# A change to a kernel

A Trainium2 kernel in Tile for eight cores. Each change is traced through the code before it is run; then its result is given, and at the end why.

## The inputs

From the reference program:

~~~python
kernel_name = 'mk_sandwich_d1_jaxref_r8_afd374'
~~~

The reference program's inputs, by name, type and shape, before any split over the cores:

~~~text
L0_attn_hidden: bfloat16 [8, 1024, 128]
L0_attn_w_norm_in: bfloat16 [128]
L0_attn_w_in_proj: bfloat16 [128, 1544]
L0_attn_conv_w: bfloat16 [256, 1, 4]
L0_attn_conv_b: bfloat16 [256]
L0_attn_w_dt: bfloat16 [8, 256]
L0_attn_b_dt: bfloat16 [256]
L0_attn_A_log: bfloat16 [8]
L0_attn_D: bfloat16 [8]
L0_attn_w_norm_out: bfloat16 [256]
L0_attn_w_out_proj: bfloat16 [256, 128]
L0_ffn_Wg: bfloat16 [128, 8]
L0_ffn_W1: bfloat16 [8, 128, 256]
L0_ffn_b1: bfloat16 [8, 256]
L0_ffn_W2: bfloat16 [8, 256, 128]
L0_ffn_b2: bfloat16 [8, 128]
~~~

## The kernel

This version passes the check below.

~~~python
import numpy as np
import concourse.bass as bass
import concourse.tile as tile
from concourse import mybir
F32 = mybir.dt.float32
F16 = mybir.dt.float16
BF16 = mybir.dt.bfloat16
ALU = mybir.AluOpType
ACT = mybir.ActivationFunctionType
AXX = mybir.AxisListType.X
EPS_RMS = float(np.finfo(np.float32).eps)
EPS_LN = 1e-5
RSD = 128 ** -0.5
NT = 8
GROUPS = ((0, 1), (2, 3), (4, 5), (6,), (7,))
NF = 2
WARM = 12
SCAN_W = 1.0
FFN_W = 0.0
HOP = 0.12
SAME = 0.09
FILL = 20.0
ORDER = [
    33, 40, 42, 58, 59, 60, 61, 62, 63, 64, 65, 66, 67, 45, 41, 52, 53, 386, 46, 49, 44, 50, 43, 1, 68, 2, 74, 72,
    70, 75, 51, 56, 47, 48, 0, 76, 71, 73, 77, 143, 5, 6, 88, 78, 13, 9, 14, 10, 90, 86, 79, 80, 91, 81, 7, 8,
    3, 4, 54, 92, 109, 89, 87, 93, 108, 94, 83, 82, 84, 23, 11, 17, 25, 24, 12, 120, 69, 116, 95, 85, 102, 110, 96, 117,
    97, 126, 118, 18, 26, 121, 124, 127, 99, 98, 101, 15, 16, 55, 112, 144, 115, 114, 113, 29, 27, 30, 28, 153, 152, 103, 119, 100,
    130, 122, 128, 125, 159, 163, 132, 123, 129, 164, 21, 104, 22, 19, 31, 20, 32, 38, 39, 34, 35, 36, 37, 160, 161, 272, 273, 133,
    131, 276, 136, 138, 282, 277, 134, 111, 57, 135, 162, 137, 139, 157, 280, 173, 146, 283, 145, 281, 278, 169, 165, 140, 279, 141, 170, 106,
    147, 158, 187, 228, 206, 250, 142, 188, 189, 166, 176, 167, 185, 174, 179, 186, 177, 180, 168, 175, 178, 181, 171, 190, 288, 192, 194, 191,
    172, 195, 105, 193, 198, 286, 199, 274, 200, 107, 196, 197, 207, 229, 208, 230, 251, 252, 287, 275, 209, 221, 213, 210, 214, 211, 156, 240,
    218, 302, 324, 222, 217, 148, 212, 257, 201, 215, 235, 150, 216, 182, 258, 289, 290, 236, 183, 219, 220, 284, 231, 237, 202, 204, 223, 232,
    285, 203, 253, 254, 184, 238, 149, 239, 233, 241, 242, 205, 262, 224, 303, 304, 234, 225, 294, 243, 154, 244, 226, 300, 301, 309, 259, 265,
    368, 346, 314, 261, 325, 326, 387, 260, 266, 245, 310, 227, 295, 331, 332, 255, 246, 388, 389, 263, 151, 247, 264, 313, 256, 291, 267, 390,
    392, 296, 391, 292, 393, 268, 369, 347, 370, 348, 394, 395, 248, 305, 311, 315, 269, 316, 293, 312, 428, 396, 398, 335, 429, 270, 271, 306,
    249, 339, 327, 317, 318, 307, 329, 340, 430, 336, 337, 375, 397, 399, 328, 400, 401, 433, 431, 434, 432, 435, 402, 353, 333, 308, 319, 376,
    404, 338, 330, 334, 403, 405, 349, 406, 371, 412, 350, 341, 320, 436, 439, 437, 414, 413, 415, 440, 438, 342, 416, 417, 418, 419, 420, 322,
    377, 344, 351, 323, 321, 343, 378, 469, 357, 423, 155, 441, 442, 443, 445, 421, 373, 352, 422, 372, 345, 444, 354, 446, 447, 361, 471, 453,
    355, 374, 470, 472, 473, 474, 454, 455, 475, 358, 407, 476, 477, 448, 362, 456, 297, 359, 356, 457, 298, 360, 458, 459, 460, 478, 480, 461,
    363, 462, 364, 366, 299, 379, 380, 565, 381, 479, 481, 424, 425, 426, 427, 463, 465, 466, 467, 468, 365, 510, 482, 483, 486, 367, 487, 484,
    485, 488, 512, 580, 382, 581, 494, 384, 584, 511, 566, 567, 383, 513, 495, 496, 514, 385, 497, 498, 573, 570, 500, 499, 537, 501, 502, 574,
    575, 587, 577, 408, 409, 449, 450, 568, 571, 569, 503, 504, 464, 505, 515, 538, 489, 516, 578, 582, 572, 539, 576, 588, 579, 585, 591, 583,
    586, 540, 517, 589, 590, 609, 541, 592, 518, 519, 623, 616, 542, 613, 610, 520, 593, 624, 617, 608, 627, 611, 543, 594, 596, 595, 614, 544,
    597, 618, 521, 598, 628, 630, 522, 545, 599, 612, 620, 621, 615, 546, 506, 507, 508, 509, 410, 411, 625, 634, 631, 632, 619, 527, 622, 547,
    626, 629, 528, 529, 548, 554, 652, 530, 635, 602, 531, 555, 556, 532, 600, 533, 666, 659, 536, 549, 633, 653, 656, 636, 654, 663, 651, 660,
    657, 661, 639, 637, 638, 557, 603, 640, 641, 601, 673, 604, 451, 452, 670, 655, 664, 534, 535, 559, 560, 561, 658, 667, 668, 662, 677, 674,
    665, 671, 703, 642, 643, 645, 646, 644, 647, 564, 678, 675, 704, 669, 695, 523, 524, 696, 490, 491, 492, 493, 525, 526, 550, 551, 552, 558,
    672, 676, 562, 563, 679, 708, 722, 697, 694, 730, 700, 705, 709, 698, 701, 605, 553, 648, 606, 680, 682, 681, 683, 684, 723, 731, 685, 686,
    687, 688, 689, 690, 607, 706, 699, 727, 702, 724, 707, 710, 732, 728, 725, 733, 735, 736, 721, 726, 729, 734, 737, 711, 712, 713, 714, 715,
    716, 717, 738, 739, 740, 741, 742, 743, 649, 691, 650, 744, 692, 718, 745, 693, 719, 720, 746, 747,
]
PICK = [
    0, 0, 0, 0, 0, 0, 0, 0, 0, 0, 0, 0, 0, 0, 0, 0, 0, 0, 0, 0, 0, 0, 0, 0, 0, 0, 0, 0, 0, 0, 0, 0, 0, 0, 0, 0, 0, 0, 0, 0, 0, 0, 0, 0, 0, 0, 0, 0,
    0, 0, 0, 0, 0, 0, 0, 0, 0, 0, 0, 0, 0, 0, 0, 0, 0, 0, 0, 0, 0, 0, 0, 0, 0, 0, 0, 0, 0, 0, 0, 0, 0, 0, 1, 1, 1, 0, 0, 0, 0, 0, 0, 0, 0, 0, 0, 0,
    0, 0, 0, 0, 1, 0, 0, 0, 0, 0, 0, 0, 0, 0, 0, 0, 0, 0, 0, 0, 0, 1, 0, 0, 0, 0, 0, 1, 0, 1, 0, 1, 0, 1, 0, 0, 0, 0, 0, 0, 0, 0, 0, 0, 0, 0, 0, 0,
    0, 0, 0, 0, 0, 0, 0, 0, 0, 0, 1, 0, 0, 0, 0, 0, 0, 0, 0, 0, 1, 0, 0, 0, 1, 0, 1, 0, 0, 0, 0, 0, 0, 0, 0, 0, 0, 0, 0, 0, 0, 0, 0, 0, 0, 0, 0, 0,
    0, 0, 0, 0, 0, 0, 0, 0, 1, 0, 0, 0, 0, 0, 0, 0, 0, 0, 0, 0, 0, 0, 0, 0, 0, 0, 0, 0, 0, 0, 0, 0, 0, 0, 0, 0, 0, 0, 0, 0, 0, 0, 0, 0, 0, 0, 0, 1,
    0, 0, 0, 0, 0, 0, 0, 0, 0, 0, 0, 0, 0, 0, 0, 0, 0, 0, 0, 0, 0, 1, 1, 0, 0, 0, 0, 0, 0, 0, 0, 0, 0, 1, 0, 0, 0, 1, 0, 1, 0, 1, 0, 1, 0, 0, 0, 0,
    0, 0, 0, 0, 0, 0, 0, 0, 0, 0, 0, 0, 0, 0, 0, 0, 0, 0, 0, 0, 0, 0, 0, 0, 0, 1, 0, 0, 0, 0, 0, 0, 0, 0, 0, 0, 0, 0, 0, 0, 0, 0, 0, 0, 0, 0, 0, 1,
    0, 0, 0, 0, 0, 0, 0, 0, 0, 0, 0, 0, 0, 0, 0, 0, 0, 0, 0, 0, 0, 1, 0, 0, 0, 0, 0, 0, 0, 0, 0, 0, 0, 0, 0, 0, 0, 0, 0, 0, 0, 0, 0, 0, 0, 0, 0, 0,
    0, 1, 0, 0, 0, 0, 0, 0, 0, 0, 1, 0, 0, 0, 0, 0, 1, 0, 2, 0, 1, 0, 0, 0, 0, 0, 0, 0, 0, 0, 0, 0, 0, 0, 0, 0, 0, 0, 0, 0, 0, 0, 0, 0, 0, 0, 0, 0,
    0, 0, 0, 1, 0, 0, 0, 0, 0, 1, 0, 2, 0, 2, 0, 0, 0, 0, 0, 0, 0, 0, 0, 0, 0, 0, 0, 0, 0, 0, 0, 0, 0, 0, 0, 0, 0, 0, 0, 0, 0, 0, 0, 0, 1, 0, 0, 0,
    0, 0, 1, 0, 1, 0, 0, 0, 0, 0, 0, 0, 0, 0, 0, 0, 0, 0, 0, 0, 0, 0, 0, 0, 1, 0, 0, 0, 0, 0, 0, 0, 0, 0, 0, 0, 0, 0, 0, 0, 0, 1, 0, 0, 0, 0, 0, 0,
    0, 0, 0, 0, 0, 0, 0, 0, 0, 0, 0, 0, 0, 0, 0, 0, 0, 0, 0, 0, 0, 0, 0, 0, 0, 0, 0, 0, 0, 0, 0, 0, 0, 0, 0, 1, 0, 0, 1, 0, 0, 0, 0, 0, 0, 0, 0, 1,
    0, 0, 0, 0, 0, 0, 0, 0, 0, 1, 0, 1, 0, 0, 0, 0, 0, 0, 0, 0, 0, 0, 0, 0, 0, 1, 0, 0, 0, 0, 0, 0, 0, 0, 0, 0, 0, 0, 0, 0, 0, 0, 0, 0, 0, 1, 0, 0,
    0, 0, 0, 0, 1, 0, 1, 0, 0, 0, 0, 0, 0, 0, 0, 0, 0, 0, 0, 0, 1, 0, 1, 0, 0, 0, 0, 0, 0, 0, 0, 0, 0, 0, 0, 1, 0, 0, 0, 0, 0, 0, 0, 0, 1, 0, 0, 0,
    0, 1, 0, 0, 0, 0, 0, 0, 0, 0, 0, 0, 0, 0, 0, 1, 0, 0, 0, 0, 0, 0, 0, 0, 0, 0, 0, 0, 0, 0, 0, 0, 0, 0, 0, 0, 0, 0, 0, 0, 0, 0, 0, 0, 1, 0, 0, 0,
    0, 0, 0, 0, 0, 0, 0, 0, 0, 0, 0, 0, 0, 0, 0, 0, 0, 0, 0, 0, 0, 0, 0, 0, 0, 0, 0, 0,
]
SLOT = [
    0, 2, 2, 1, 3, 1, 3, 0, 2, 5, 2, 4, 5, 3, 1, 1, 3, 4, 4, 3, 5, 4, 2, 1, 5, 4, 0, 3, 2, 1, 1, 5, 3, 2, 4, 5, 5, 1, 3, 1, 5, 4, 2, 0, 0, 0, 0, 5,
    5, 1, 5, 1, 3, 1, 0, 4, 1, 0, 3, 0, 2, 3, 0, 4, 2, 4, 3, 3, 1, 4, 2, 5, 2, 1, 4, 3, 4, 4, 5, 5, 4, 2, 3, 0, 0, 5, 5, 0, 5, 2, 2, 2, 1, 1, 3, 3,
    3, 1, 0, 1, 1, 5, 4, 0, 0, 3, 4, 5, 5, 0, 4, 2, 2, 3, 0, 3, 1, 4, 0, 5, 2, 0, 5, 1, 4, 0, 3, 5, 2, 1, 3, 0, 0, 3, 0, 3, 5, 3, 1, 0, 5, 1, 5, 5,
    2, 3, 4, 0, 0, 3, 1, 3, 1, 4, 3,
]
def input_shard_spec():
    return {"L0_attn_hidden": (("core_a", "core_b", "hbm"), None, None)}
class Buf:
    def __init__(self, pool):
        self.pool, self.left, self.slot = pool, 0, None
class Op:
    pass
class Plan:
    def __init__(self, pools):
        self.ops, self.writer, self.readers, self.base = [], {}, {}, 0.0
        self.free = {k: [(0.0, t) for t in v] for k, v in pools.items()}
    def buf(self, pool):
        return Buf(pool)
    def op(self, eng, cost, fn, r=(), w=(), after=(), lat=HOP, prio=0.0, at=0.0, alt=()):
        o = Op()
        o.i, o.lat, o.prio, o.at = len(self.ops), lat, prio + self.base, at
        o.opts = [(eng, cost, fn), *alt]
        deps = set(after)
        for k in r:
            if k in self.writer:
                deps.add(self.writer[k])
        for k in w:
            if k in self.writer:
                deps.add(self.writer[k])
            deps.update(self.readers.get(k, ()))
        for k in r:
            self.readers.setdefault(k, []).append(o)
        for k in w:
            self.writer[k] = o
            self.readers[k] = []
        o.bufs = []
        for k in (*r, *w):
            b = k[0] if isinstance(k, tuple) else k
            if isinstance(b, Buf) and b not in o.bufs:
                o.bufs.append(b)
                b.left += 1
        deps.discard(o)
        o.deps, o.succ = deps, []
        for d in deps:
            d.succ.append(o)
        self.ops.append(o)
        return o
    def run(self):
        bufs = []
        for o in self.ops:
            for b in o.bufs:
                if b.slot is None:
                    b.slot = self.free[b.pool][SLOT[len(bufs)]][1]
                    bufs.append(b)
        assert sorted(ORDER) == list(range(len(self.ops))) and len(bufs) == len(SLOT)
        done = set()
        for i in ORDER:
            o = self.ops[i]
            assert all(d.i in done for d in o.deps)
            done.add(i)
            o.opts[PICK[i]][2]()
def kernel(tc, ins, outs):
    nc = tc.nc
    def full(h):
        return h[tuple(slice(None) for _ in h.shape)]
    P = lambda n: full(ins["L0_attn_" + n])
    F = lambda n: full(ins["L0_ffn_" + n])
    out = outs[0]
    V, S, G, T, D = nc.vector, nc.scalar, nc.gpsimd, nc.tensor, nc.sync
    k = np.arange(128)
    row_np = np.zeros((1, 1024))
    row_np[0] = np.tile(-FILL * (127 - k), 8)
    row_d = nc.inline_tensor(row_np.astype(np.float16))
    blk_np = np.zeros((128, 2, 8))
    for c in range(256):
        blk_np[c % 128, c // 128, c // 32] = 1
    sel_np = np.zeros((128, 8, 128))
    for e in range(8):
        sel_np[e, e] = 1
    blk_d = nc.inline_tensor(blk_np.reshape(128, 16).astype(np.float16))
    sel_d = nc.inline_tensor(sel_np.reshape(128, 1024).astype(np.float16))
    from contextlib import ExitStack
    with ExitStack() as es:
        cp = es.enter_context(tc.sbuf_pool(name="const", bufs=1))
        pp = es.enter_context(tc.psum_pool(name="ps", bufs=1))
        dp = es.enter_context(tc.tile_pool(name="dr", bufs=1, space=bass.MemoryType.DRAM))
        def c1(shape, dt, name):
            return cp.tile(shape, dt, name=name)
        banks = [pp.tile([128, 512], F32, name=f"bank{i}") for i in range(8)]
        pl = Plan({"one": banks[: 8 - NF], "f": banks[8 - NF :]})
        op = pl.op
        def pe(*cols):
            return sum(max(0.03, 0.0005 * c) for c in cols)
        def act(n, ps=True, x=0):
            return ((61 if ps else 112) + n) / 1200 + 0.093 * x
        def dve(n, m=1):
            return (66 + n / m) / 960
        def pool(n):
            return 0.1 + 0.0019 * n
        def bank(b):
            return b.slot[:]
        def bank16(b):
            return b.slot[:].bitcast(F16)
        def evict(dst, src, n, r, w, f16=False, after=(), prio=0.0):
            return op("ACT", act(n), lambda: S.copy(dst, src()), r=r, w=w, after=after, prio=prio, alt=[("DVE", dve(n, 2 if f16 else 1), lambda: V.tensor_copy(dst, src()))])
        def dma(fn, tr, r, w, prio=0.0):
            q = object()
            op("SP", 0.37, fn, r=r, w=[q, *w], lat=0.68, prio=prio)
            op("DQ", tr, lambda: None, r=[q], w=w, lat=0.95, prio=prio)
        order_ = [1000.0]
        def load(name, shape, dt, src, tr, dst=None, w=None):
            t = c1(shape, dt, name) if dst is None else None
            o = t[:] if dst is None else dst
            order_[0] -= 1
            dma(lambda: D.dma_start(out=o, in_=src), tr, [], [w or name], order_[0])
            return t
        bias = c1([128, 256], BF16, "bias")
        op("POOL", 0.25, lambda: G.memset(bias[:], 0.0), w=["bias0"], prio=60, at=0.9)
        xt = c1([128, NT, 128], BF16, "xt")
        xsrc = P("hidden")[0].rearrange("(t p) d -> p t d", p=128)
        load("x0", None, None, xsrc[:, 0:4], 0.73, dst=xt[:, 0:4], w="x0")
        alog = load("alog", [128, 8], BF16, P("A_log").partition_broadcast(128), 0.06)
        load("x1", None, None, xsrc[:, 4:8], 0.73, dst=xt[:, 4:8], w="x1")
        win = load("win", [128, 1544], BF16, P("w_in_proj")[:, :], 1.17)
        nrm = load("nrm", [128, 1], BF16, P("w_norm_in").unsqueeze(1), 0.06)
        blk_t = load("blk", [128, 16], F16, blk_d[:, :], 0.06)
        blk = blk_t[:].rearrange("p (a b) -> p a b", a=2)
        wdt = load("wdt", [8, 256], BF16, P("w_dt")[:, :], 0.02)
        cw = load("cw", [128, 256, 4], BF16, P("conv_w").rearrange("c o k -> (c o k)").partition_broadcast(128), 0.8)
        bdt = load("bdt", [128, 2], BF16, P("b_dt").rearrange("(k p) -> p k", p=128), 0.12)
        order_[0] -= 1
        dma(lambda: D.dma_start(out=bias[0:1, :], in_=P("conv_b").unsqueeze(0)), 0.02, ["bias0"], ["bias"], order_[0])
        dsk = load("dsk", [128, 8], BF16, P("D").partition_broadcast(128), 0.06)
        wo = load("wo", [128, 2, 128], BF16, P("w_out_proj").rearrange("(k p) d -> p k d", p=128), 0.37)
        nro = load("nro", [128, 2], BF16, P("w_norm_out").rearrange("(k p) -> p k", p=128), 0.12)
        w1 = load("w1", [128, 8, 256], BF16, F("W1").rearrange("e d h -> d e h"), 1.56)
        w1r = load("w1r", [128, 8, 256], BF16, F("W1")[:, 0, :].partition_broadcast(128), 1.6)
        wg = load("wg", [128, 8], BF16, F("Wg")[:, :], 0.06)
        b2 = c1([128, 128], BF16, "b2p")
        op("DVE", 0.1, lambda: V.memset(b2[:], 0.0), w=["b20"], alt=[("POOL", 0.2, lambda: G.memset(b2[:], 0.0))])
        order_[0] -= 1
        dma(lambda: D.dma_start(out=b2[0:8, :], in_=F("b2")[:, :]), 0.02, ["b20"], ["b2"], order_[0])
        w2 = load("w2", [128, 16, 128], BF16, F("W2").rearrange("e (k p) d -> p (e k) d", p=128), 2.9)
        sel_t = load("sel", [128, 1024], F16, sel_d[:, :], 0.73)
        sel = sel_t[:].rearrange("p (a b) -> p a b", a=8)
        nhalf = c1([128, 8], F32, "nhalf")
        op("POOL", 0.05, lambda: G.memset(nhalf[:], -0.5), w=["nhalf"], prio=90, at=0.9)
        hn = c1([128, NT, 128], F16, "hn")
        hnT = c1([128, 3 + NT * 128], F16, "hnT")
        op("POOL", 0.05, lambda: G.memset(hnT[:, 0:3], 0.0), w=["hnTpad"], prio=60, at=0.9)
        wz = c1([128, 512], F16, "wz")
        op("POOL", 0.45, lambda: G.memset(wz[:], 0.0), w=["wz"], prio=80, at=0.9)
        eul = c1([128, 8], F32, "eul")
        op("POOL", 0.1, lambda: G.memset(eul[:], float(np.e)), w=["eul"], prio=60, at=0.9)
        epsl = c1([128, 1], F32, "epsl")
        op("POOL", 0.05, lambda: G.memset(epsl[:], EPS_LN), w=["epsl"], prio=10, at=0.9)
        bq3 = c1([128, 1], F32, "bq3")
        op("POOL", 0.05, lambda: G.memset(bq3[:], (EPS_LN / 128) ** 0.5), w=["bq3"], prio=10, at=0.9)
        ident, tri, gt, ones, e0, gm = (c1([128, 128], F16, n)[:] for n in ("ident", "tri", "gt", "ones", "e0", "gm"))
        op("POOL", 0.2, lambda: G.memset(ones, 1.0), w=["ones"], prio=60, at=0.9)
        op("POOL", 0.25, lambda: G.affine_select(out=ident, in_=ones, pattern=[[1, 128]], compare_op=ALU.is_equal, fill=0.0, base=0, channel_multiplier=-1), r=["ones"], w=["ident"], prio=60)
        op("POOL", 0.25, lambda: G.affine_select(out=gt, in_=ones, pattern=[[-1, 128]], compare_op=ALU.is_ge, fill=0.0, base=-1, channel_multiplier=1), r=["ones"], w=["gt"], prio=50)
        op("POOL", 0.25, lambda: G.affine_select(out=gm, in_=ones, pattern=[[-1, 128]], compare_op=ALU.is_ge, fill=0.0, base=-1, channel_multiplier=1), r=["ones"], w=["gm"], prio=50)
        op("POOL", 0.1, lambda: G.memset(gm[0:1, :], 1.0), w=["gm"], prio=50)
        op("POOL", 0.25, lambda: G.affine_select(out=tri, in_=ones, pattern=[[1, 128]], compare_op=ALU.is_ge, fill=0.0, base=0, channel_multiplier=-1), r=["ones"], w=["tri"], prio=50)
        op("POOL", 0.2, lambda: G.memset(e0, 0.0), w=["e0"], prio=50, at=0.9)
        op("POOL", 0.1, lambda: G.memset(e0[0:1, :], 0.5), w=["e0"], prio=50)
        nrmA = c1([128, 8], F32, "nrmA")
        alf = c1([128, 8], F32, "alf")
        op("DVE", 0.08, lambda: V.tensor_copy(alf[:], alog[:]), r=["alog"], w=["alf"])
        op("POOL", 1.65, lambda: G.tensor_tensor(nrmA[:], eul[:], alf[:], ALU.pow), r=["alf", "eul"], w=["nrmA"], prio=20)
        dum = c1([128, 8], F32, "dum")
        op("ACT", 1.4, lambda: S.activation(dum[:], nhalf[:], ACT.Sqrt, scale=-1.0), r=["nhalf"], w=["dum"], prio=90)
        op("DVE", 0.08, lambda: V.tensor_scalar(nrmA[:], nrmA[:], -1.0 / 32, None, ALU.mult), r=["nrmA"], w=["nrmA"])
        def pow_(dst, src, n, r, w, prio=0.0):
            return op("POOL", 0.35 + 0.16 * n, lambda: G.tensor_tensor(dst, src, nhalf[:, 0:n], ALU.pow), r=["nhalf", *r], w=w, prio=prio)
        b_ = pl.buf("one")
        for i in range(WARM):
            op("PE", pe(512), lambda b_=b_: T.matmul(bank(b_), wz[:, 0:128], wz[:], start=True, stop=True), r=["wz"], w=[b_], prio=200 if i < 7 else -100)
        sq_ops = []
        mv = c1([128, NT, 2], F32, "mv")
        vs = c1([128, NT], F32, "vs")
        sc1 = c1([128, NT], F32, "sc1")
        nm1 = c1([128, NT], F32, "nm1")
        ve = c1([128, NT], F32, "ve")
        veE = c1([128, NT], F32, "veE")
        veB = c1([128, NT], F32, "veB")
        rve = c1([128, NT], F32, "rve")
        st6 = c1([128, NT, 6], F32, "st6")
        for g in range(2):
            sl = slice(4 * g, 4 * g + 4)
            for t in range(4 * g, 4 * g + 4):
                op("DVE", 0.22, lambda t=t: V.bn_stats(st6[:, t], xt[:, t]), r=[f"x{g}"], w=[("st6", t)], prio=20 - 20 * g)
                op("DVE", 0.07, lambda t=t: V.bn_aggr(mv[:, t], st6[:, t]), r=[("st6", t)], w=[("mv", t)], prio=20 - 20 * g)
            mvg = [("mv", t) for t in range(4 * g, 4 * g + 4)]
            op("DVE", 0.08, lambda sl=sl: V.tensor_scalar(vs[:, sl], mv[:, sl, 1], 1.0 + EPS_RMS, EPS_RMS * EPS_LN, ALU.mult, ALU.add), r=mvg, w=[("vs", g)], prio=20 - 20 * g)
            sq_ops.append(op("ACT", 0.12, lambda sl=sl: S.activation(vs[:, sl], vs[:, sl], ACT.Sqrt), r=[("vs", g)], w=[("vs", g)], prio=90))
            op("DVE", 0.08, lambda sl=sl: V.reciprocal(sc1[:, sl], vs[:, sl]), r=[("vs", g)], w=[("sc1", g)], prio=60)
            op("DVE", 0.1, lambda sl=sl: V.scalar_tensor_tensor(nm1[:, sl], mv[:, sl, 0], -1.0, sc1[:, sl], ALU.mult, ALU.mult), r=[("sc1", g), *mvg], w=[("nm1", g)])
            for t in range(4 * g, 4 * g + 4):
                op("DVE", 0.23, lambda t=t: V.tensor_scalar(hn[:, t], xt[:, t], mv[:, t, 0:1], sc1[:, t : t + 1], ALU.subtract, ALU.mult), r=[f"x{g}", ("mv", t), ("sc1", g), ("nm1", g)], w=[("hn", t)], prio=20 - 20 * g,
                   alt=[("ACT", act(128, False, 2), lambda t=t: S.activation(hn[:, t], xt[:, t], ACT.Identity, scale=sc1[:, t : t + 1], bias=nm1[:, t : t + 1]))])
        allmv = [("mv", t) for t in range(8)]
        op("DVE", 0.08, lambda: V.tensor_scalar(ve[:], mv[:, :, 1], EPS_LN, None, ALU.add), r=allmv, w=["ve"], prio=20)
        sq_ops.append(op("ACT", 0.12, lambda: S.activation(veB[:], ve[:], ACT.Sqrt, scale=EPS_LN / 128), r=["ve"], w=["veB"], prio=90))
        dumo = op("ACT", 1.4, lambda: S.activation(dum[:], nhalf[:], ACT.Softplus), r=["nhalf"], w=["dum"], after=sq_ops, prio=90)
        op("DVE", 0.08, lambda: V.tensor_scalar(veE[:], ve[:], EPS_LN, None, ALU.mult), r=["ve"], w=["veE"])
        op("DVE", 0.08, lambda: V.reciprocal(rve[:], ve[:]), r=["ve"], w=["rve"])
        op("DVE", 0.08, lambda: V.tensor_scalar(rve[:], rve[:], 1.0 / 256, None, ALU.mult), r=["rve"], w=["rve"])
        W = c1([128, 1544], F16, "W")
        for nm, a, b, c in (("Wd", 1536, 1544, 1.0), ("WB", 512, 1536, 1.0), ("Wx", 256, 512, 0.5), ("Wz", 0, 256, 0.5)):
            op("DVE", dve(b - a, 4) + 0.05, lambda a=a, b=b, c=c: V.tensor_scalar(W[:, a:b], win[:, a:b], nrm[:], c, ALU.mult, ALU.mult), r=["win", "nrm"], w=[nm])
        wx = c1([128, 4, 256], F16, "wx")
        for kk in range(4):
            op("POOL", pool(256), lambda kk=kk: G.tensor_tensor(wx[:, kk], W[:, 256:512], cw[:, :, kk], ALU.mult), r=["Wx", "cw"], w=[("wx", kk)], alt=[("DVE", dve(256), lambda kk=kk: V.tensor_tensor(wx[:, kk], W[:, 256:512], cw[:, :, kk], ALU.mult))])
        wxs = [("wx", kk) for kk in range(4)]
        wdT = c1([8, 128], F16, "wdT")
        wc = c1([128, 256], F16, "wc")
        b_ = pl.buf("one")
        op("PE", pe(128), lambda b_=b_: T.transpose(bank16(b_)[0:8, 0:128], W[:, 1536:1544], ident), r=["Wd", "ident"], w=[b_])
        evict(wdT[:], lambda b_=b_: bank16(b_)[0:8, 0:128], 128, [b_], ["wdT"], True, prio=40)
        b_ = pl.buf("one")
        op("PE", pe(256) + 0.1, lambda b_=b_: T.matmul(bank(b_)[:, 0:256], wdT[:], wdt[:], start=True, stop=True), r=["wdT", "wdt"], w=[b_])
        evict(wc[:], lambda b_=b_: bank(b_)[:, 0:256], 256, [b_], ["wc"], prio=40)
        bT = c1([128, 8, 128], F16, "bT")
        K = c1([128, 4, 2, 128], F16, "K")
        b_ = pl.buf("one")
        def f(b_=b_):
            for j in range(8):
                T.transpose(bank16(b_)[:, 128 * j : 128 * j + 128], W[:, 512 + 128 * j : 640 + 128 * j], ident)
        op("PE", pe(*[128] * 8), f, r=["WB", "ident"], w=[b_])
        evict(bT[:].rearrange("p a b -> p (a b)"), lambda b_=b_: bank16(b_), 1024, [b_], ["bT"], True)
        for j in range(2):
            b_ = pl.buf("one")
            def f(b_=b_, j=j):
                r = slice(64 * j, 64 * j + 64)
                for i in range(4):
                    T.matmul(bank(b_)[:, 128 * i : 128 * i + 128], bT[r, 4 + i], bT[r, i], start=True, stop=True)
            op("PE", pe(*[128] * 4) + 0.15, f, r=["bT"], w=[b_])
            evict(K[:, :, j, :], lambda b_=b_: bank(b_).rearrange("p (a c) -> p a c", a=4), 512, [b_], [("K", j)])
        for g in range(2):
            b_ = pl.buf("one")
            def f(b_=b_, g=g):
                for j in range(4):
                    T.transpose(bank16(b_)[:, 128 * j : 128 * j + 128], hn[:, 4 * g + j], ident)
            op("PE", pe(*[128] * 4), f, r=[("hn", t) for t in range(4 * g, 4 * g + 4)] + ["ident"], w=[b_])
            o = hnT[:, 3 + 512 * g : 3 + 512 * (g + 1)]
            evict(o, lambda b_=b_: bank16(b_)[:, 0:512], 512, [b_], [("hnT", g)], True)
        def hT(t, sh=0):
            return hnT[:, 3 - sh + t * 128 : 3 - sh + (t + 1) * 128]
        sp = c1([128, 2, 1024], F16, "sp")
        a16 = c1([128, NT, 8], F16, "a16")
        EWD = c1([128, 2, 3, 4, 8], F32, "EWD")
        sps_ops = []
        for g in range(2):
            for kk in range(2):
                b_ = pl.buf("one")
                op("PE", pe(512), lambda b_=b_, kk=kk, g=g: T.matmul(bank(b_), wc[:, 128 * kk : 128 * kk + 128], hnT[:, 3 + 512 * g : 515 + 512 * g], start=True, stop=True), r=["wc", ("hnT", g)], w=[b_], prio=40)
                o = op("ACT", act(512, True, 1), lambda b_=b_, kk=kk, g=g: S.activation(sp[:, kk, 512 * g : 512 * g + 512], bank(b_), ACT.Softplus, bias=bdt[:, kk : kk + 1]), r=[b_, "bdt"], w=[("sp", g, kk)], after=[dumo], prio=40)
                sps_ops.append(o)
            b_ = pl.buf("one")
            def f(b_=b_, g=g):
                for j in range(4):
                    t = 4 * g + j
                    for kk in range(2):
                        T.matmul(bank(b_)[:, 8 * j : 8 * j + 8], sp[:, kk, 128 * t : 128 * t + 128], blk[:, kk], start=(kk == 0), stop=(kk == 1))
            op("PE", pe(*[1] * 8), f, r=[("sp", g, 0), ("sp", g, 1), "blk"], w=[b_], prio=40)
            op("DVE", 0.12, lambda b_=b_, g=g: V.tensor_tensor(a16[:, 4 * g : 4 * g + 4], bank(b_)[:, 0:32].rearrange("p (a b) -> p a b", a=4), nrmA[:].unsqueeze(1).to_broadcast([128, 4, 8]), ALU.mult), r=[b_, "nrmA"], w=[("a16", g)], prio=40)
        zx = c1([128, NT, 512], F16, "zx")
        th = c1([128, 3, 512], F32, "th")
        zx_mm = {}
        def zxs(t):
            b_ = pl.buf("one")
            def f():
                o = bank(b_)[:, 256:512]
                T.matmul(bank(b_)[:, 0:256], hT(t), W[:, 0:256], start=True, stop=True)
                T.matmul(o, e0, bias[:], start=True, stop=False)
                for kk in range(4):
                    T.matmul(o, hT(t, 3 - kk), wx[:, kk], start=False, stop=(kk == 3))
            zx_mm[t] = op("PE", pe(*[256] * 6), f, r=["Wz", "bias", "e0", "hnTpad", *wxs, ("hnT", 0)] + ([("hnT", 1)] if t >= 4 else []), w=[b_])
            op("ACT", act(512), lambda: S.activation(th[:, t % 3], bank(b_), ACT.Tanh), r=[b_], w=[("th", t % 3)], after=[expo])
            op("DVE", dve(512), lambda: V.scalar_tensor_tensor(zx[:, t], th[:, t % 3], 1.0, bank(b_), ALU.add, ALU.mult), r=[b_, ("th", t % 3)], w=[("zx", t)])
        expo = op("ACT", 1.4, lambda: S.activation(dum[:], nhalf[:], ACT.Exp), r=["nhalf"], w=["dum"], after=sps_ops, prio=90)
        def ewds(g):
            b_ = pl.buf("one")
            def f(b_=b_, g=g):
                a_fl = a16[:, 4 * g : 4 * g + 4].rearrange("p a b -> p (a b)")
                for i, m in enumerate((tri, gt, ones)):
                    T.matmul(bank(b_)[:, 32 * i : 32 * i + 32], m, a_fl, start=True, stop=True)
            op("PE", 0.11, f, r=[("a16", g), "tri", "gt", "ones"], w=[b_])
            op("ACT", act(96), lambda b_=b_, g=g: S.activation(EWD[:, g].rearrange("p a b c -> p (a b c)"), bank(b_)[:, 0:96], ACT.Exp), r=[b_], w=[("EWD", g)], after=[expo])
        U = c1([128, 8, NT * 128], F16, "U")
        def us(g):
            for h in range(8):
                b_ = pl.buf("one")
                op("PE", pe(512), lambda b_=b_, h=h: T.matmul(bank(b_), K[:, h // 2, h % 2], hnT[:, 3 + 512 * g : 3 + 512 * (g + 1)], start=True, stop=True), r=[("K", h % 2), ("hnT", g)], w=[b_])
                evict(U[:, h, 512 * g : 512 * (g + 1)], lambda b_=b_: bank(b_), 512, [b_], [("U", g, h)])
        xc = c1([128, NT, 128], F32, "xc")
        for g in range(2):
            op("POOL", pool(512), lambda g=g: G.tensor_tensor(xc[:, 4 * g : 4 * g + 4], xt[:, 4 * g : 4 * g + 4], mv[:, 4 * g : 4 * g + 4, 0:1].to_broadcast([128, 4, 128]), ALU.subtract), r=[f"x{g}", *[("mv", t) for t in range(4 * g, 4 * g + 4)]], w=[("xc", g)])
        wof = c1([128, 2, 128], F32, "wof")
        wos = c1([128, 2], F32, "wos")
        woc = c1([128, 2, 128], F16, "woc")
        for kk in range(2):
            op("DVE", 0.2, lambda kk=kk: V.tensor_scalar(wof[:, kk], wo[:, kk], nro[:, kk : kk + 1], None, ALU.mult), r=["wo", "nro"], w=[("wof", kk)])
        op("DVE", dve(256), lambda: V.tensor_reduce(wos[:], wof[:], axis=AXX, op=ALU.add), r=[("wof", 0), ("wof", 1)], w=["wos"])
        op("DVE", 0.08, lambda: V.tensor_scalar(wos[:], wos[:], 1.0 / 128, None, ALU.mult), r=["wos"], w=["wos"])
        for kk in range(2):
            op("DVE", 0.2, lambda kk=kk: V.tensor_scalar(woc[:, kk], wof[:, kk], wos[:, kk : kk + 1], None, ALU.subtract), r=["wos", ("wof", kk)], w=[("woc", kk)])
        w1c = c1([128, 8, 256], F16, "w1c")
        for i in range(4):
            op("POOL", pool(512), lambda i=i: G.tensor_tensor(w1c[:, 2 * i : 2 * i + 2], w1[:, 2 * i : 2 * i + 2], w1r[:, 2 * i : 2 * i + 2], ALU.subtract), r=["w1", "w1r"], w=[("w1c", i)], alt=[("DVE", dve(512, 2), lambda i=i: V.tensor_tensor(w1c[:, 2 * i : 2 * i + 2], w1[:, 2 * i : 2 * i + 2], w1r[:, 2 * i : 2 * i + 2], ALU.subtract))])
        op("POOL", 0.55, lambda: G.dma_start(out=w1c[0:1], in_=F("b1").unsqueeze(0)), r=[("w1c", i) for i in range(4)], w=["w1c"], lat=2.5)
        Rt = c1([128, 4, 8, 128], F16, "Rt")
        Mt = c1([128, 4, 8, 128], F16, "Mt")
        MGt = c1([128, 4, 8, 128], F16, "MGt")
        DI = c1([128, 8, 128], F16, "DI")
        op("POOL", pool(1024) - 0.1, lambda: G.tensor_tensor(DI[:], ident.unsqueeze(1).to_broadcast([128, 8, 128]), dsk[:].unsqueeze(2).to_broadcast([128, 8, 128]), ALU.mult), r=["ident", "dsk"], w=["DI"])
        xw = c1([128, NT, 8, 32], F16, "xw")
        Sn = c1([128, NT, 8, 32], F16, "Sn")
        Sd = c1([128, NT, 8, 32], F16, "Sd")
        t1 = c1([128, NT, 256], F16, "t1")
        yt = c1([128, NT, 256], F16, "yt")
        junk = c1([128, 256], F32, "junk")
        yT = c1([128, NT, 2, 128], F16, "yT")
        ssq = c1([128, NT], F32, "ssq")
        def xv(t):
            return zx[:, t, 256:512].rearrange("p (h q) -> p h q", h=8)
        def h8(ap):
            return ap.rearrange("p (a b) -> p a b", a=8)
        def fl(ap):
            return ap.rearrange("p a b -> p (a b)")
        def ewd(i, t):
            return EWD[:, t // 4, i, t % 4].unsqueeze(2).to_broadcast([128, 8, 32])
        mgs = []
        for t in range(NT):
            g = t // 4
            if t % 4 == 0:
                pl.base = SCAN_W * (NT - 1 - t)
                us(g)
                for i in range(4):
                    zxs(t + i)
                ewds(g)
            pl.base = SCAN_W * (NT - 1 - t)
            zk = ("zx", t)
            uk = [("U", g, h) for h in range(8)]
            op("POOL", 1.05, lambda t=t: G.affine_select(out=Rt[:, t % 4], in_=a16[:, t].unsqueeze(2).to_broadcast([128, 8, 128]), pattern=[[0, 8], [1, 128]], compare_op=ALU.is_ge, fill=FILL, base=0, channel_multiplier=-1), r=[("a16", g)], w=[("R", t % 4)], prio=10)
            dma(lambda t=t: D.dma_start(out=fl(Rt[0:1, t % 4]), in_=row_d[:, :]), 0.01, [], [("R", t % 4)], 10)
            for j in range(2):
                bd = pl.buf("one")
                def f(t=t, bd=bd, j=j):
                    T.matmul(bank(bd), gm, fl(Rt[:, t % 4, 4 * j : 4 * j + 4]), start=True, stop=True)
                dop = op("PE", pe(512), f, r=[("R", t % 4), "gm"], w=[bd], after=mgs[-6:-5])
                op("ACT", act(512), lambda t=t, bd=bd, j=j: S.activation(fl(Mt[:, t % 4, 4 * j : 4 * j + 4]), bank(bd), ACT.Exp), r=[bd], w=[("M", t % 4, j)], after=[expo])
                bg = pl.buf("one")
                def f(t=t, bg=bg, j=j):
                    T.matmul(bank(bg).rearrange("p (a b) -> p a b", a=4), hT(t), U[:, 4 * j : 4 * j + 4, t * 128 : (t + 1) * 128], start=True, stop=True)
                op("PE", pe(512), f, r=[("hnT", g), *uk[4 * j : 4 * j + 4]], w=[bg], after=[dop])
                mgs.append(op("DVE", dve(512), lambda t=t, bg=bg, j=j: V.tensor_tensor(fl(MGt[:, t % 4, 4 * j : 4 * j + 4]), bank(bg), fl(Mt[:, t % 4, 4 * j : 4 * j + 4]), ALU.mult), r=[bg, ("M", t % 4, j)], w=[("MG", t % 4, j)]))
            if 0 < t < NT - 1:
                op("DVE", dve(256), lambda t=t: V.tensor_tensor(Sd[:, t], Sn[:, t], ewd(2, t), ALU.mult), r=[("Sn", t), ("EWD", g)], w=[("Sd", t)], alt=[("POOL", pool(256), lambda t=t: G.tensor_tensor(Sd[:, t], Sn[:, t], ewd(2, t), ALU.mult))])
            bs, bi = pl.buf("one"), pl.buf("one")
            if t < NT - 1:
                op("POOL", pool(256), lambda t=t: G.tensor_tensor(xw[:, t], xv(t), ewd(1, t), ALU.mult), r=[zk, ("EWD", g)], w=[("xw", t)], alt=[("DVE", dve(256), lambda t=t: V.tensor_tensor(xw[:, t], xv(t), ewd(1, t), ALU.mult))])
                def f(t=t, bs=bs):
                    o = bank(bs)[:, 256:512]
                    T.matmul(o, hn[:, t], fl(xw[:, t]), start=True, stop=(t == 0))
                    if t > 0:
                        T.matmul(o, ident, fl(Sd[:, t]), start=False, stop=True)
                op("PE", pe(256, 256), f, r=[("hn", t), ("xw", t)] + ([("Sd", t)] if t else []), w=[(bs, 1)])
                evict(fl(Sn[:, t + 1]), lambda bs=bs: bank(bs)[:, 256:512], 256, [(bs, 1)], [("Sn", t + 1)])
            if t > 0:
                def f(t=t, bi=bi):
                    for h in range(8):
                        T.matmul(bank(bi)[:, 32 * h : 32 * h + 32], U[:, h, t * 128 : (t + 1) * 128], Sn[:, t, h], start=True, stop=True)
                op("PE", pe(*[32] * 8) - 0.05, f, r=[("Sn", t), *uk], w=[bi])
                op("DVE", dve(256), lambda t=t, bi=bi: V.tensor_tensor(h8(t1[:, t]), h8(bank(bi)[:, 0:256]), ewd(0, t), ALU.mult), r=[bi, ("EWD", g)], w=[("t1", t)])
            by = pl.buf("one")
            def f(t=t, by=by):
                if t > 0:
                    T.matmul(bank(by)[:, 0:256], ident, t1[:, t], start=True, stop=False)
                for h in range(8):
                    T.matmul(bank(by)[:, 32 * h : 32 * h + 32], DI[:, h], xv(t)[:, h], start=(t == 0), stop=False)
                    T.matmul(bank(by)[:, 32 * h : 32 * h + 32], MGt[:, t % 4, h], xv(t)[:, h], start=False, stop=(t == 0 or h == 7))
            op("PE", pe(256, *[32] * 16) - 0.09, f, r=["DI", ("MG", t % 4, 0), ("MG", t % 4, 1), zk] + ([("t1", t)] if t else []), w=[by])
            op("DVE", dve(256), lambda t=t, by=by: V.tensor_tensor(yt[:, t], bank(by)[:, 0:256], zx[:, t, 0:256], ALU.mult), r=[by, zk], w=[("y", t)])
            op("ACT", act(256, False, 1), lambda t=t: S.activation(junk[:], yt[:, t], ACT.Square, accum_out=ssq[:, t : t + 1]), r=[("y", t)], w=[("ssq", t)])
            def f(t=t, by=by):
                for kk in range(2):
                    T.transpose(bank16(by)[:, 512 + 128 * kk : 640 + 128 * kk], yt[:, t, 128 * kk : 128 * (kk + 1)], ident)
            op("PE", pe(128, 128), f, r=[("y", t)], w=[(by, 1)])
            evict(fl(yT[:, t]), lambda by=by: bank16(by)[:, 512:768], 256, [(by, 1), by], [("yT", t)], True)
        pl.base = 0.0
        x1 = c1([128, NT, 128], F32, "x1")
        at = c1([128, NT, 128], F32, "at")
        xn = c1([128, NT, 128], F16, "xn")
        xnT = c1([128, NT * 128], F16, "xnT")
        osb = c1([128, NT, 128], BF16, "osb")
        sm8 = lambda name, w=1, dt=F32: c1([128, NT, w], dt, name)
        rs, q, q2, q3, q4, sm = (c1([128, NT], F32, n) for n in ("rs", "q", "q2", "q3", "q4", "sm"))
        mf = c1([128, NT, 2], F32, "mf")
        u = c1([128, NT, 128], F32, "u")
        xp = c1([128, NT, 128], F32, "xp")
        mx, ex, ms = (c1([128, NT, 8], F32, n) for n in ("mx", "ex", "ms"))
        s16 = c1([128, NT, 128], F16, "s16")
        op("DVE", 0.35, lambda: V.memset(s16[:], 0.0), w=[("s16", gi) for gi in range(len(GROUPS))], alt=[("POOL", 0.95, lambda: G.memset(s16[:], 0.0))])
        sT = c1([128, NT * 128], F16, "sT")
        sBs = [c1([128, 8, 128 * len(ts)], F16, f"sB{i}") for i, ts in enumerate(GROUPS[:-2])]
        xs = c1([128, 6, 512], F16, "xs")
        hs = c1([128, 8, 512], F16, "hs")
        nxs, exo, lastw = [0], [], []
        nhs = [0]
        every = [c1([128, 8, 128 * w], BF16, f"every{i}") for i, w in enumerate([len(ts) for ts in GROUPS])]
        last = len(GROUPS) - 1
        def post(gi, ts):
            n, t0 = len(ts), ts[0]
            sl = slice(t0, t0 + n)
            c0 = 128 * t0
            xb = xnT[:, c0 : c0 + 128 * n]
            xg = ("xc", t0 // 4)
            op("DVE", 0.09, lambda: V.scalar_tensor_tensor(rs[:, sl], ssq[:, sl], 256 * EPS_RMS, rve[:, sl], ALU.add, ALU.mult), r=["rve", *[("ssq", t) for t in ts]], w=[("rs", gi)])
            pow_(rs[:, sl], rs[:, sl], n, [("rs", gi)], [("rs", gi)])
            bo = pl.buf("one")
            def f():
                for j, t in enumerate(ts):
                    for kk in range(2):
                        T.matmul(bank(bo)[:, 128 * j : 128 * (j + 1)], yT[:, t, kk], woc[:, kk], start=(kk == 0), stop=(kk == 1))
            op("PE", pe(*[128] * 2 * n), f, r=[*[("yT", t) for t in ts], ("woc", 0), ("woc", 1)], w=[(bo, j) for j in range(n)])
            for j, t in enumerate(ts):
                op("DVE", 0.26, lambda j=j, t=t: V.scalar_tensor_tensor(at[:, t], bank(bo)[:, 128 * j : 128 * (j + 1)], rs[:, t : t + 1], xc[:, t], ALU.mult, ALU.add), r=[(bo, j), ("rs", gi), xg], w=[("at", t)])
                if gi >= last - 1:
                    op("ACT", act(128, False, 2), lambda t=t: S.activation(junk[:, 0:128], at[:, t], ACT.Square, scale=RSD, bias=veB[:, t : t + 1], accum_out=q[:, t : t + 1]), r=[("at", t), "veB"], w=[("q", t)])
                else:
                    op("ACT", act(128, False, 1), lambda t=t: S.activation(junk[:, 0:128], at[:, t], ACT.Square, scale=RSD, accum_out=q[:, t : t + 1]), r=[("at", t)], w=[("q", t)])
            if gi < last - 1:
                op("DVE", 0.08, lambda: V.tensor_tensor(q[:, sl], q[:, sl], veE[:, sl], ALU.add), r=["veE"], w=[("q", t) for t in ts], alt=[("POOL", 0.15, lambda: G.tensor_tensor(q[:, sl], q[:, sl], veE[:, sl], ALU.add))])
            pow_(q2[:, sl], q[:, sl], n, [("q", t) for t in ts], [("q2", gi)])
            for t in ts:
                op("DVE", 0.26, lambda t=t: V.scalar_tensor_tensor(x1[:, t], at[:, t], q2[:, t : t + 1], xc[:, t], ALU.mult, ALU.add), r=[("at", t), ("q2", gi), xg], w=[("x1", t)])
                if gi >= last - 1:
                    op("ACT", act(128, False, 2), lambda t=t: S.activation(junk[:, 0:128], x1[:, t], ACT.Square, scale=RSD, bias=bq3[:], accum_out=q3[:, t : t + 1]), r=[("x1", t), "bq3"], w=[("q3", t)])
                else:
                    op("ACT", act(128, False, 1), lambda t=t: S.activation(junk[:, 0:128], x1[:, t], ACT.Square, scale=RSD, accum_out=q3[:, t : t + 1]), r=[("x1", t)], w=[("q3", t)])
            if gi < last - 1:
                op("DVE", 0.08, lambda: V.tensor_scalar(q3[:, sl], q3[:, sl], EPS_LN, None, ALU.add), w=[("q3", t) for t in ts], alt=[("POOL", 0.18, lambda: G.tensor_scalar(q3[:, sl], q3[:, sl], EPS_LN, None, ALU.add))])
            pow_(q3[:, sl], q3[:, sl], n, [("q3", t) for t in ts], [("q3g", gi)])
            bx = pl.buf("one")
            for j, t in enumerate(ts):
                op("DVE", 0.2, lambda t=t: V.tensor_scalar(xn[:, t], x1[:, t], q3[:, t : t + 1], None, ALU.mult), r=[("x1", t), ("q3g", gi)], w=[("xn", t)],
                   alt=[("ACT", act(128, False, 1), lambda t=t: S.activation(xn[:, t], x1[:, t], ACT.Copy, scale=q3[:, t : t + 1])), ("POOL", 0.36, lambda t=t: G.tensor_scalar(xn[:, t], x1[:, t], q3[:, t : t + 1], 1.0, ALU.mult, ALU.mult))])
                op("PE", pe(128), lambda j=j, t=t: T.transpose(bank16(bx)[:, 128 * j : 128 * j + 128], xn[:, t], ident), r=[("xn", t)], w=[(bx, j)])
            evict(xb, lambda: bank16(bx)[:, 0 : 128 * n], 128 * n, [(bx, j) for j in range(n)], [("xnT", gi)], True)
            op("POOL", pool(128 * n), lambda: G.tensor_tensor(x1[:, sl], x1[:, sl], mv[:, sl, 0:1].to_broadcast([128, n, 128]), ALU.add), r=allmv, w=[("x1", t) for t in ts], prio=-20)
            xd_ = dp.tile([128 * n, 128], F32, name=f"xd{gi}")
            dma(lambda: D.dma_start(out=xd_[:, :].rearrange("(j p) d -> p j d", p=128), in_=x1[:, sl]), 0.17 * n, [("x1", t) for t in ts], [("xd", gi)])
            dma(lambda: D.dma_start(out=xp[:, sl], in_=xd_[:, :].rearrange("(p j) d -> p j d", j=n)), 0.17 * n, [("xd", gi)], [("xp", gi)])
            bgt = pl.buf("one")
            def f():
                for j in range(n):
                    T.matmul(bank(bgt)[:, 8 * j : 8 * j + 8], xb[:, 128 * j : 128 * (j + 1)], wg[:], start=True, stop=True)
            op("PE", pe(*[8] * n), f, r=[("xnT", gi), "wg"], w=[bgt])
            lg = lambda: bank(bgt)[:, 0 : 8 * n].rearrange("p (a b) -> p a b", a=n)
            for j, t in enumerate(ts):
                op("DVE", 0.07, lambda j=j, t=t: V.max(mx[:, t], bank(bgt)[:, 8 * j : 8 * j + 8]), r=[bgt], w=[("mx", t)])
            mxs = [("mx", t) for t in ts]
            op("DVE", 0.11, lambda: V.tensor_tensor(ex[:, sl], lg(), mx[:, sl, 0:1].to_broadcast([128, n, 8]), ALU.subtract), r=[bgt, *mxs], w=[("ex", gi)])
            ex_ = op("ACT", act(8 * n, False), lambda: S.activation(ex[:, sl], ex[:, sl], ACT.Exp), r=[("ex", gi)], w=[("ex", gi)])
            exo.append(ex_)
            if gi == last:
                op("ACT", 1.4, lambda: S.activation(dum[:], nhalf[:], ACT.Sqrt, scale=-1.0), r=["nhalf"], w=["dum"], after=exo)
            for j, t in enumerate(ts):
                op("DVE", 0.14, lambda j=j, t=t: V.scalar_tensor_tensor(ms[:, t], bank(bgt)[:, 8 * j : 8 * j + 8], mx[:, t, 1:2], ex[:, t], ALU.is_ge, ALU.mult, accum_out=sm[:, t : t + 1]), r=[bgt, ("mx", t), ("ex", gi)], w=[("ms", t)])
            mss = [("ms", t) for t in ts]
            op("DVE", 0.08, lambda: V.reciprocal(sm[:, sl], sm[:, sl]), r=mss, w=[("sm", gi)])
            op("DVE", 0.1, lambda: V.tensor_tensor(s16[:, sl, 0:8], ms[:, sl], sm[:, sl].unsqueeze(2).to_broadcast([128, n, 8]), ALU.mult), r=[*mss, ("sm", gi)], w=[("s16", gi)])
            bst = pl.buf("one")
            def f():
                for j, t in enumerate(ts):
                    T.transpose(bank16(bst)[:, 128 * j : 128 * j + 128], s16[:, t], ident)
            op("PE", pe(*[128] * n), f, r=[("s16", gi)], w=[bst])
            evict(sT[:, c0 : c0 + 128 * n], lambda: bank16(bst)[:, 0 : 128 * n], 128 * n, [bst], [("sT", gi)], True)
            op("POOL", 0.15, lambda: G.memset(xb[0:1, :], 1.0), r=[], w=[("xnT", gi)])
            if gi < last - 1:
                sd = dp.tile([8, 128 * n], F16, name=f"sd{gi}")
                dst = sBs[gi]
                dma(lambda: D.dma_start(out=sd[:], in_=sT[0:8, c0 : c0 + 128 * n]), 0.01, [("sT", gi)], [("sd", gi)])
                dma(lambda: D.dma_start(out=dst[:], in_=sd[:, :].partition_broadcast(128)), 0.8 * n, [("sd", gi)], [("sB", gi)])
        def ffn(gi, ts):
            n, t0 = len(ts), ts[0]
            fp = FFN_W * (last - gi)
            w = 128 * n
            c0 = 128 * t0
            xb = xnT[:, c0 : c0 + w]
            bf = pl.buf("f")
            fst = [None]
            def f():
                for j in range(n):
                    T.matmul(bank(bf)[:, 128 * j : 128 * (j + 1)], sT[:, c0 + j : c0 + w : n], b2[:], start=(j == 0), stop=False, skip_group_check=True)
            op("PE", pe(*[128] * n), f, r=[("sT", gi), "b2"], w=[bf], after=lastw[-1:])
            ne, nh = 512 // w, 256 // w
            for e in range(0, 8, ne):
                xk = nxs[0] % 6
                nxs[0] += 1
                xo = xs[:, xk].rearrange("p (a b) -> p a b", a=ne)
                xi = xb.unsqueeze(1).to_broadcast([128, ne, w])
                if gi >= last - 1:
                    bb = pl.buf("one")
                    def f(e=e, bb=bb):
                        for i in range(ne):
                            T.matmul(bank(bb)[:, w * i : w * (i + 1)], sel[:, e + i], sT[:, c0 : c0 + w], start=True, stop=True)
                    op("PE", pe(512), f, r=[("sT", gi), "sel"], w=[bb], prio=fp)
                    op("DVE", dve(512), lambda bb=bb, xo=xo, xi=xi: V.tensor_tensor(xo, xi, bank(bb).rearrange("p (a b) -> p a b", a=ne), ALU.mult), r=[bb, ("xnT", gi)], w=[("xs", xk)], prio=fp)
                else:
                    a_ = (xo, xi, sBs[gi][:, e : e + ne], ALU.mult)
                    op("DVE", dve(512, 2), lambda a_=a_: V.tensor_tensor(*a_), r=[("sB", gi), ("xnT", gi)], w=[("xs", xk)], prio=fp, alt=[("POOL", pool(512), lambda a_=a_: G.tensor_tensor(*a_))])
                for e2 in range(e, e + ne, nh):
                    hk = nhs[0] % 8
                    nhs[0] += 1
                    bh = pl.buf("one")
                    def f(e=e, e2=e2, bh=bh, xo=xo):
                        for i in range(nh):
                            for kk in range(2):
                                c = w * (2 * i + kk)
                                T.matmul(bank(bh)[:, c : c + w], w1c[:, e2 + i, 128 * kk : 128 * (kk + 1)], xo[:, e2 + i - e], start=True, stop=True)
                    op("PE", pe(512), f, r=["w1c", ("xs", xk)], w=[bh], prio=fp)
                    op("ACT", act(512), lambda bh=bh, hk=hk: S.activation(hs[:, hk], bank(bh), ACT.Relu), r=[bh], w=[("hs", hk)], prio=fp, alt=[("DVE", dve(512), lambda bh=bh, hk=hk: V.tensor_scalar(hs[:, hk], bank(bh), 0.0, None, ALU.max))])
                    def f(e2=e2, hk=hk):
                        for i in range(nh):
                            for kk in range(2):
                                for j in range(n):
                                    c = w * (2 * i + kk)
                                    T.matmul(bank(bf)[:, 128 * j : 128 * (j + 1)], hs[:, hk, c + j : c + w : n], w2[:, 2 * (e2 + i) + kk], start=False, stop=(e2 + i == 7 and kk == 1), skip_group_check=True)
                    lastw.append(op("PE", pe(*[128] * 4), f, r=[("hs", hk), "w2"], w=[bf], prio=fp))
            sl = slice(t0, t0 + n)
            for j, t in enumerate(ts):
                op("DVE", 0.21, lambda j=j, t=t: V.bn_stats(st6[:, t], bank(bf)[:, 128 * j : 128 * (j + 1)]), r=[bf], w=[("st6", t)])
                op("DVE", 0.08, lambda t=t: V.bn_aggr(mf[:, t], st6[:, t]), r=[("st6", t)], w=[("mf", t)])
            mfs = [("mf", t) for t in ts]
            if gi == last:
                op("ACT", 0.19, lambda: S.activation(q4[:, sl], mf[:, sl, 1], ACT.Sqrt, bias=epsl[:]), r=["epsl", "dum", *mfs], w=[("q4g", gi)])
                op("DVE", 0.08, lambda: V.reciprocal(q4[:, sl], q4[:, sl]), r=[("q4g", gi)], w=[("q4g", gi)])
            else:
                op("DVE", 0.08, lambda: V.tensor_scalar(q4[:, sl], mf[:, sl, 1], EPS_LN, None, ALU.add), r=mfs, w=[("q4g", gi)])
                pow_(q4[:, sl], q4[:, sl], n, [("q4g", gi)], [("q4g", gi)])
            split = [list(ts)]
            for si, tt in enumerate(split):
                for t in tt:
                    j = t - t0
                    op("DVE", 0.26, lambda j=j, t=t: V.scalar_tensor_tensor(u[:, t], bank(bf)[:, 128 * j : 128 * (j + 1)], mf[:, t, 0:1], q4[:, t : t + 1].to_broadcast([128, 128]), ALU.subtract, ALU.mult), r=[bf, ("q4g", gi), ("mf", t)], w=[("u", t)])
                    op("DVE", 0.21, lambda t=t: V.tensor_tensor(osb[:, t], u[:, t], xp[:, t], ALU.add), r=[("u", t), ("xp", gi)], w=[("osb", t)], alt=[("POOL", 0.41, lambda t=t: G.tensor_tensor(osb[:, t], u[:, t], xp[:, t], ALU.add))] if gi < last else [])
                def f(tt=tt, si=si):
                    ev = every[gi + si][:]
                    inc = cc.remote_dma_broadcast_einops(ev, fl(osb[:, tt[0] : tt[-1] + 1]), remote_sem=cc.sems[gi + si], repeat="R p f -> S p R f")
                    cc.wait_inc(cc.sems[gi + si], inc, acquire=[ev])
                qk = object()
                op("POOL", 0.1, f, r=[("osb", t) for t in tt], w=[qk], lat=0.7)
                op("DQ", 0.73 * len(tt), lambda: None, r=[qk], w=[("ev", gi, si)], lat=1.2)
                dma(lambda: D.dma_start(out=out[:, c0 : c0 + w, :].rearrange("r (p j) d -> p r (j d)", j=n), in_=every[gi][:]), 1.56, [("ev", gi, 0)], [("out", gi)])
        for gi, ts in enumerate(GROUPS):
            pl.base = SCAN_W * (NT - 1 - ts[-1])
            post(gi, ts)
        pl.base = 0.0
        for gi, ts in enumerate(GROUPS):
            ffn(gi, ts)
        cc = es.enter_context(tc.collective(replica_groups=[list(range(8))], shared_outs=[ev[:] for ev in every], sems=len(every)))
        with tc.manual_schedule():
            pl.run()
~~~

## The check

Each version is built for the chip and then run in the instruction-level simulator with its race detector on. The run must end, and the outputs must be finite and agree with the reference within bounds. A version can fail by a data race, a semaphore race, a deadlock, NaN or inf, wrong values, a read of memory that it has not written, or a refusal by the build. The simulator fills memory that was never written with NaN and refuses most reads of bytes that still belong to an earlier tile. Tile gives a tile its slot at its first write; tiles of one tag take their slots in the order in which the code first writes them, while other ready work may be reordered; a deadlock over slots is found when the kernel is built. The race detector takes semaphore waits and drains, with what follows from them, as order. Queue order serves between TensorE's matmuls and transposes, except in the row-tile case below; on another engine it does not order a compute instruction's write after an earlier compute instruction's read, whatever the distance. It also counts as data races, when nothing orders them, two engines on one PSUM bank and 32-partition quadrant, reads included; two matmuls from different row tiles of one tiling mode into one bank and quadrant; and two Pool instructions in which different Q7 cores both read or both write the same 16 partitions, the cores being counted from each operand's start partition. A wait on an engine's compute instruction covers its earlier compute instructions. Most reads of SBUF or PSUM bytes last written under another tensor's name are refused, padding included.

## Change 1, to the kernel above

~~~diff
--- before.py
+++ after.py
@@ -2,6 +2,7 @@
 import concourse.bass as bass
 import concourse.tile as tile
 from concourse import mybir
+from concourse.libnrt import ArmIdentity, fabric_of
 F32 = mybir.dt.float32
 F16 = mybir.dt.float16
 BF16 = mybir.dt.bfloat16
@@ -75,6 +76,16 @@
 ]
 def input_shard_spec():
     return {"L0_attn_hidden": (("core_a", "core_b", "hbm"), None, None)}
+def arms():
+    ids = [ArmIdentity(k, n=128) for k in range(128)]
+    fabric = fabric_of("TRN2")
+    out = []
+    for a in ids:
+        to = next(int(b) % 8 for b in ids if b.pa.rid == a.pa.rid and b.logical % 8 == 0)
+        mask = fabric.reachable_engines(a.pa.rid, (int(a) % 8) // 2, a.pa.rid, to // 2)
+        out.append((a.logical % 8, to, mask))
+    return out
+ARMS = arms()
 class Buf:
     def __init__(self, pool):
         self.pool, self.left, self.slot = pool, 0, None
@@ -620,8 +631,11 @@
                     op("DVE", 0.21, lambda t=t: V.tensor_tensor(osb[:, t], u[:, t], xp[:, t], ALU.add), r=[("u", t), ("xp", gi)], w=[("osb", t)], alt=[("POOL", 0.41, lambda t=t: G.tensor_tensor(osb[:, t], u[:, t], xp[:, t], ALU.add))] if gi < last else [])
                 def f(tt=tt, si=si):
                     ev = every[gi + si][:]
-                    inc = cc.remote_dma_broadcast_einops(ev, fl(osb[:, tt[0] : tt[-1] + 1]), remote_sem=cc.sems[gi + si], repeat="R p f -> S p R f")
-                    cc.wait_inc(cc.sems[gi + si], inc, acquire=[ev])
+                    for arm in tc.SwitchCoreId([mybir.EngineType.Pool], n=128):
+                        rank, to, mask = ARMS[int(arm)]
+                        cc.remote_dma(ev[:, rank], fl(osb[:, tt[0] : tt[-1] + 1]), remote_sem=cc.sems[gi + si], pid=to, routing_id=arm.pa.rid, dma_engine_mask=mask)
+                        if rank == 0:
+                            cc.wait_inc(cc.sems[gi + si], sum(bin(ARMS[k][2]).count("1") for k in range(8)), acquire=[ev])
                 qk = object()
                 op("POOL", 0.1, f, r=[("osb", t) for t in tt], w=[qk], lat=0.7)
                 op("DQ", 0.73 * len(tt), lambda: None, r=[qk], w=[("ev", gi, si)], lat=1.2)
@@ -632,6 +646,8 @@
         pl.base = 0.0
         for gi, ts in enumerate(GROUPS):
             ffn(gi, ts)
+        for ev in every:
+            V.memset(ev[:], 0.0)
         cc = es.enter_context(tc.collective(replica_groups=[list(range(8))], shared_outs=[ev[:] for ev in every], sems=len(every)))
         with tc.manual_schedule():
             pl.run()
~~~

### Trace

Step 1. The hunks, in order.
- Hunk 1 imports `ArmIdentity` and `fabric_of` from `concourse.libnrt`.
- Hunk 2 builds the Python table `ARMS`: 128 tuples of `(rank, to, mask)`, indexed by physical core id.
- Hunk 3 replaces `cc.remote_dma_broadcast_einops` and the unconditional `cc.wait_inc` with a Pool switch over 128 core ids. Each arm sends one `cc.remote_dma` into `ev[:, rank]` on core `to`. The wait sits under `if rank == 0`. It touches `every[0..4]`, `osb` and `cc.sems[0..4]`.
- Hunk 4 adds five VectorE memsets to zero, one over each whole `every` tile, before the collective is opened.

Step 2. `ARMS`: is `to` one core for each group of eight? For each `a`, `to` is the first `int(b) % 8` with `b.pa.rid == a.pa.rid` and `b.logical % 8 == 0`. So every core of a chip gets the same `to`, the physical index on that chip of the core whose logical rank is 0. The core with logical 0 has rank 0 and sends to itself. Rank 3 sends to rank 0's core. Rank 7 sends to rank 0's core. No tuple names a destination other than rank 0. The mask is computed from core pairs, `(int(a) % 8) // 2` and `to // 2`. The definitions of `logical`, `rid` and `reachable_engines` are not printed.

Step 3. Shapes of the transfer. For group 0, `ts = (0, 1)`, `every[0]` is `[128, 8, 256]` BF16, so `ev[:, rank]` is `[128, 256]`. The source `fl(osb[:, 0:2])` is `[128, 256]` BF16. For group 2, (4, 5), the shapes are the same. For group 4, (7,), `ev[:, rank]` is `[128, 128]` and so is the source. Ranks 0 to 7 are disjoint columns, so no two senders overlap in the destination. `split = [list(ts)]` has one entry, so `si = 0` and the indices `gi + si` run 0 to 4 over five tiles and five semaphores.

Step 4. Does the semaphore count add up on rank 0? The wait value is `sum(bin(ARMS[k][2]).count("1") for k in range(8))`, one count per set engine bit over eight senders. The Trainium skill says that the engines taking part in a DMA finish independently and each posts +1 after its data, and that only the full count means all data landed. Waiting for the whole sum is of that form: one semaphore per group, eight senders, and no partial value is used. That `cc.remote_dma` increments once per mask bit is builder behaviour that is not printed. The sum uses `ARMS[0..7]`, the first chip's masks, which suits an eight-core run on that chip. Nothing printed contradicts the count, so no hang is established here.

Step 5. Could a semaphore be met by different increments? Each `cc.sems[gi]` has one wait on rank 0, at the total of all eight senders. No subset can reach that total. On ranks 1 to 7 the semaphore is neither incremented by these sends nor waited for. No semaphore race follows.

Step 6. Is the added memset ordered against remote writes? `V.memset(ev[:], 0.0)` is traced before `tc.collective(..., shared_outs=[...])`, and the remote sends run inside `pl.run()`, after it. If a peer's write could land on rank 0 before its memset, the data would be erased. The collective receives these tiles as `shared_outs` after the memsets, which is where a readiness handshake would pick up the earlier write; its body is not shown. Physically the first send also comes after the whole scan and the FFN of group 0, far behind five short memsets. The printed order gives no fault.

Step 7. Operands and space. A VectorE memset to SBUF of BF16 zeros is legal. Sizes per partition are 4096 B for the three pair tiles and 2048 B for the two singles, and the tiles existed already, so SBUF does not grow. Pool issues the sends as before, with no PSUM operand. `SwitchCoreId` on Pool is placed inside an operation run under `manual_schedule`; its acceptance there is unseen.

Step 8. What waits went with the removed block? Before, every core executed `cc.wait_inc(..., acquire=[ev])`, then its SP queue ran `D.dma_start(out=out[:, c0 : c0 + w, :]..., in_=every[gi][:])`. Now ranks 1 to 7 have no wait. Do they read unwritten bytes? The memset of hunk 4 writes all of `every[gi]` under its own name, and Tile orders the SP read after that VectorE write. Finite zeros are read, so neither NaN nor an unwritten read arises, and with no remote write arriving there nothing races with that read.

Step 9. What then does each core put out? The store is not inside the switch. It runs on all eight cores and covers `out[:, c0:c0+w, :]` for all eight r.
- Rank 0: after its wait, `every[gi]` holds eight ranks' rows, so `out` is complete.
- Rank 3: `ev[:, 3]` on rank 3 is never written by the send, because the send goes to rank 0's memory. Even its own slice stays zero. `out` is zero for all r.
- Rank 7: the same.
Over the five groups, columns 0 to 1023 of `out` on these seven cores are all zeros. No later operation writes `out` or `every`.

Step 10. Does any line make the other cores' outputs irrelevant? `input_shard_spec` shards only `L0_attn_hidden`; no output spec is printed. `out` has a leading extent of 8 on every core, and the passing kernel fills it fully on every core. If each core owns an output and all are compared, seven of eight are zeros against a nonzero normalised result. If only the first core's output is compared, the change is harmless. The stated check says that the outputs must agree, with no exemption for ranks 1 to 7. The memsets look designed to make those ranks' stores finite, which fits a design gathering to one core on purpose, so a pass remains possible.

Step 11. Weighing. The shapes, the semaphore total and the coverage of the first reads close on printed lines; the remote DMA's increment rule and the handshake over `shared_outs` do not, and are only possible faults. The effect that is certain on every schedule is that ranks 1 to 7 store zeros for the whole result. The expectation is that the run ends with finite outputs and that the comparison rejects the zero outputs as wrong values, unless only rank 0 is compared.

Verdict before the run: it gives wrong values (chance of passing: 37 in 100).

### Result

The version passed the check.

## Why change 1 passed

A near version read memory that it had not written, or went out of bounds:

~~~text
concourse.bass_interp.WorkerFailure: Worker process crashed during simulation: 3 (exit code 1)
Worker 3 raised RuntimeError: Attempt to read data for sbuf tensor every0_209 (id: 102) accessed memory that's uninitialized
~~~

From that version to this one:

~~~diff
--- before.py
+++ after.py
@@ -647,4 +647,6 @@
         for gi, ts in enumerate(GROUPS):
             ffn(gi, ts)
+        for ev in every:
+            V.memset(ev[:], 0.0)
         cc = es.enter_context(tc.collective(replica_groups=[list(range(8))], shared_outs=[ev[:] for ev in every], sems=len(every)))
         with tc.manual_schedule():
~~~

The change narrows the gather to one core: `if b.logical % 8 == 0` gives every sender the same `to`, so all eight slices `ev[:, rank]` land on the logical-0 core. The place most likely to break is the store from `every[gi][:]`, which stands outside the switch and runs on all eight cores. On logical ranks 1 to 7 no send writes `every`.

The near version shows it: worker 3 stopped on reading `every0_209` as uninitialized. The two versions differ only in `V.memset(ev[:], 0.0)`, which writes each whole tile under its own name before the store reads it. The deciding rule, from the check's text, is that unwritten SBUF may as a rule not be read.

The wait is announced only in the arms whose `rank` is 0. `wait_inc` executes nothing itself; the store after the join waits for the largest count over the arms, and the join pads the other arms up to it. The other ranks therefore neither hang nor skip a count. On rank 0 the total is the sum of the eight masks' set bits.

Ranks 1 to 7 then likely store zeros. The pass means that their copies of `out` do not decide the comparison; likely only rank 0's copy does. The printed lines do not say so. That the memsets precede every peer's write on a chip was not run.

The trace in hindsight. Step 10 leaned the wrong way. It set out both readings, then counted "no exemption for ranks 1 to 7" in favour of the one in which all eight copies of `out` are compared. The check's text names no core. In the passing kernel each core fills all of `out`, eight identical copies, so comparing one is enough; `to`, `if rank == 0` and zeros written only for the remaining cores all fit a result read on one core. Step 11 then made the rejection the expected outcome, keeping the case that only rank 0 is compared as an exception.

Step 8 says ranks 1 to 7 "have no wait", and step 5 says their semaphore is not waited for. The join pads those arms to rank 0's count, so "no wait" is wrong for the code after the switch. Step 8 also says that every core "executed" `cc.wait_inc` before the change; the call only declares a count, and it was the store, a later read of `ev`, that waited.

Step 8's main finding, that the memset supplies the bytes read by the store, is right and is what the near version's message confirms. Step 4 left the increment count open; the completed run with no semaphore race supports the sum. Step 9's zeros on seven cores are likely right, but do not fail the check.

To carry over. When an all-to-all gather becomes a gather to one core, check that the cores left out still have written bytes behind every store outside the switch, and establish which core's output is compared before forecasting wrong values.
